# A change to a kernel

A Trainium2 kernel in raw Bass. Each change is traced through the code before it is run; then its result is given, and at the end why.

## The inputs

From the reference program:

~~~python
kernel_name = 'mk_gnn_resnorm_d1_gnn_r8_120e50'
_drawn_inputs = setup_inputs
def setup_inputs(seed: int=0):
    np.random.seed(seed)
    _w = jnp.asarray
    def _rec_inputs():
        import jax
        import jax.numpy as jnp
        _gk = jax.random.key(seed)
        x = -0.000202 + 1 * jax.random.normal(jax.random.fold_in(_gk, 1), (6250, 128), jnp.float32)
        src = jax.random.randint(jax.random.fold_in(_gk, 2), (100000,), 0, 6250, jnp.int32)
        dst = jnp.minimum((6250 * jax.random.uniform(jax.random.fold_in(_gk, 3), (100000,)) ** 2.0).astype(jnp.int32), 49999)
        _o = jnp.argsort(dst, stable=True)
        src = src[_o]
        dst = dst[_o]
        edge_attr_128 = -8.16379e-05 + 0.999858 * jax.random.normal(jax.random.fold_in(_gk, 12), (100000, 128), jnp.float32)
        return (x, src, dst, edge_attr_128)
    x, src, dst, edge_attr_128 = _rec_inputs()
    def _L0_gnn_setup():
        import jax, jax.numpy as jnp
        import numpy as np
        N, E, D = (6250, 100000, 128)
        SLOPE = 0.2
        key = jax.random.key(seed)
        ks = jax.random.split(key, 8)
        x = jax.random.normal(ks[0], (N, D), dtype=jnp.float32)
        alpha = jax.random.normal(ks[1], (E, D), dtype=jnp.float32)
        Wl = jax.random.normal(ks[2], (D, D), dtype=jnp.float32) / np.sqrt(D).astype(np.float32)
        bl = jax.random.normal(ks[3], (D,), dtype=jnp.float32) * 0.01
        Wr = jax.random.normal(ks[4], (D, D), dtype=jnp.float32) / np.sqrt(D).astype(np.float32)
        br = jax.random.normal(ks[5], (D,), dtype=jnp.float32) * 0.01
        src = jax.random.randint(ks[6], (E,), 0, N, dtype=jnp.int64)
        dst = jax.random.randint(ks[7], (E,), 0, N, dtype=jnp.int64)
        return {'x': x, 'alpha': alpha, 'Wl': Wl, 'bl': bl, 'Wr': Wr, 'br': br, 'src': src, 'dst': dst}
    _L0_gnn_all = _L0_gnn_setup()
    _L0_gnn_in = {k: v for k, v in _L0_gnn_all.items() if k in ('Wl', 'bl', 'Wr', 'br')}
    del _L0_gnn_all
    return {'x': x, 'src': src, 'dst': dst, 'edge_attr_128': edge_attr_128, 'L0_gnn_Wl': _L0_gnn_in['Wl'], 'L0_gnn_bl': _L0_gnn_in['bl'], 'L0_gnn_Wr': _L0_gnn_in['Wr'], 'L0_gnn_br': _L0_gnn_in['br']}
def setup_inputs(seed=0):
    import zlib
    import numpy as np
    out = dict(_drawn_inputs(seed))
    spreads = {}
    factors = {'L0_gnn_bl': 8.0, 'L0_gnn_br': 8.0}
    for name, (base, spread) in spreads.items():
        noise = np.random.default_rng([zlib.crc32(name.encode()), seed]).standard_normal(out[name].shape)
        drawn = base * np.exp(spread * noise) if base else spread * noise
        out[name] = jnp.asarray(drawn.astype(out[name].dtype))
    for name, factor in factors.items():
        out[name] = (out[name] * factor).astype(out[name].dtype)
    return out
~~~

## The kernel

This version passes the check below. Parts that the changes do not touch are left out, as marked.

~~~python
def build_gnn_layer(nc, x, src, dst, edge_attr, w_left, b_left, w_right, b_right, out):
    from contextlib import ExitStack
    import concourse.bass as bass
    from concourse import mybir
    f32, i32, bf16 = mybir.dt.float32, mybir.dt.int32, mybir.dt.bfloat16
    ALU = mybir.AluOpType
    ACT = mybir.ActivationFunctionType
    EngineType = mybir.EngineType
    P = 128
    N, D = x.shape
    E = src.shape[0]
    BLOCKS = -(-N // P)
    ROWS_LAST = N - (BLOCKS - 1) * P
    WIDE = 4
    CHUNKS = -(-E // (8 * P)) * 8
    SHORT = CHUNKS * P - E
    CR, SR = CHUNKS // 8, SHORT // 8
    SPLIT = SHORT * (P - 1)
    PAIRS = CHUNKS + BLOCKS - 1
    STEPS = PAIRS // WIDE
    PR = PAIRS // 8
    GE = WIDE * P
    ROW = 2 * D
    SLOTS = 8
    ATTRS = 5
    LINES = 5
    EDGES = 8
    FIRST = 6
    FRONT = 16
    BIG = 1.0e38
    SLOPE = 0.2
    EPS = 1.0e-5
    TINY = 1.0e-15
    FAR = 16384.0
    CW = 2 * P + 1
    CH = 7
    QUAD = 4
    EARLY = 3
    SHARED = 8
    MOST = 4
    QUADS = -(-BLOCKS // QUAD)
    ACC = (BLOCKS + WIDE - 1) * P
    SPARE = ACC
    RECIP = [STEPS - 7, STEPS - 5, STEPS - 4, STEPS - 3, STEPS - 2, STEPS - 1, STEPS]
    READY = [(CH * (c + 1) + CHUNKS - 2) // WIDE for c in range(CH)]
    assert all(a > b for a, b in zip(RECIP, READY))
    assert D == P and SHORT % 8 == 0 and PAIRS % 8 == 0 and BLOCKS % CH == 0
    assert CR <= P and PR <= P and ROWS_LAST < P and SPLIT + (CHUNKS - SHORT) * P == E
    rows_dram = nc.dram_tensor("gather_rows", [N, ROW], f32, kind="Internal").ap()
    chunk_dram = nc.dram_tensor("chunk_rows", [CHUNKS, CW], i32, kind="Internal").ap()
    line_dram = nc.dram_tensor("step_lines", [STEPS, 5 * GE], bf16, kind="Internal").ap()
    ctx = ExitStack()
    with ctx:
        def sb(name, shape, dt=f32):
            return ctx.enter_context(nc.sbuf_tensor(name, shape, dt))
        def pb(name, shape=(P, 512), dt=f32):
            return ctx.enter_context(nc.psum_tensor(name, list(shape), dt))
        def sem(name):
            return ctx.enter_context(nc.semaphore(name))
        right = sb("right", [P, BLOCKS, 3, D], bf16)
        right_f = right[:, :, :, :].rearrange("p b h d -> p (b h d)")
        recip = right_f[:, 0:2 * BLOCKS * D].bitcast(f32)
        xT_all = right_f[:, BLOCKS * D:3 * BLOCKS * D].bitcast(f32).rearrange("p (b d) -> p b d", b=BLOCKS)
        acc = sb("acc", [P, 2, ACC + 4])
        table = acc[:, :, :].rearrange("p c n -> p (c n)")[:, 0:BLOCKS * ROW].rearrange("p (b c) -> p b c", b=BLOCKS)
# ... lines 66 to 76 left out
        B = sb("B", [P, 3, GE])
# ... lines 78 to 81 left out
        ex = sb("ex", [P, 2, 2, WIDE, D])
        step_t = sb("step_t", [P, STEPS * 4], i32)
        step_pe = sb("step_pe", [33, STEPS + 4, 8], i32)
        ident = sb("ident", [P, P])
        minus = sb("minus", [P, P])
# ... lines 87 to 89 left out
        iota_n = sb("iota_n", [P, P])
        iota_p = sb("iota_p", [P, P], i32)
        node = sb("node", [P, P], bf16)
        n2 = sb("n2", [P, P])
        total = sb("total", [P, P])
        n_part = sb("n_part", [P, P])
        node_h = sb("node_h", [P, P], bf16)
        node_c = sb("node_c", [P, 1])
        eight_i = sb("eight_i", [P, 8], i32)
        eight_f = sb("eight_f", [P, 8])
        bias = sb("bias", [P, 2, D])
        both = sb("both", [P, 1, D])
        none = sb("none", [1, 1], i32)
        eps = sb("eps", [P, 1])
        tiny = sb("tiny", [P, 1])
        chunk_at = sb("chunk_at", [PR, 8], i32)
        small = sb("small", [PR, 16, 8])
        small_i = sb("small_i", [PR, 4, 8], i32)
        step_f = sb("step_f", [PR, 4, 2, 4])
        step_i = sb("step_i", [PR, 4, 2, 4], i32)
        stats = sb("stats", [P, CH, 6])
        mv = sb("mv", [P, 2, CH, 2])
        logs = sb("logs", [P, 2, CH])
        rstd = sb("rstd", [P, 2, CH])
        shift = sb("shift", [P, 2, CH])
        flat = lambda a: a.rearrange("p s i d -> p (s i d)")
        w_in = flat(ex[:, 0, :, :, :])[:, 0:2 * D].rearrange("p (h d) -> p h d", h=2)
        wT = flat(ex[:, 1, :, :, :])[:, 0:2 * D]
        attr_f, xg_f = flat(attr[:, :, :, :]), flat(xg[:, :, :, :])
        iota_i = xg_f[:, 0:PAIRS].bitcast(i32)
        iota_f = xg_f[:, 1024:1024 + PAIRS]
        hits = xg_f[0:CR, 3072:3072 + PAIRS].bitcast(bf16).rearrange("p (a k) -> p a k", a=2)
        pair_i = attr_f[0:PR, 0:8 * CW].bitcast(i32).rearrange("p (t c) -> p t c", t=8)
        dst_f = flat(ex[:, 0, :, :, :])[0:PR, :].rearrange("p (t e) -> p t e", t=8)
        dst_rows = xg_f[0:CR, 6656:7680].bitcast(i32).rearrange("p (j e) -> p j e", j=8)
        prev_dst = dst_rows[:, :, 0]
        src_f = xg_f[0:PR, 2048:3072].rearrange("p (t e) -> p t e", t=8)
        lines = xg_f[0:PR, 5120:5120 + 5 * GE].bitcast(bf16).rearrange("p (s h e) -> p s h e", s=2, h=5)
        diff = onehot[0:PR, 0:2, :, :].rearrange("p a i n -> p (a i) n")
        rel2 = B[0:PR, 0:2, :].rearrange("p a e -> p (a e)").rearrange("p (t e) -> p t e", t=8)
        sq = s[0:PR, :, :, :].rearrange("p a i d -> p a (i d)")
        halves = lambda a: a.rearrange("p (s j) e -> p s (j e)", s=2)
        y = attr_f[:, 0:2 * CH * D].rearrange("p (c b d) -> p c b d", c=2, b=CH)
        ps_u = [pb("ps_u0"), pb("ps_u1")]
        ps_sT = pb("ps_sT")
        ps_q = pb("ps_q")
        ps_z = pb("ps_z")
        ps_w = pb("ps_w", (P, 2, 512))
        ps_F = pb("ps_F")
        ps_x = [ps_z, ps_F]
        ps_left = [ps_sT, ps_u[0]]
        ps_right = [ps_u[1][:, :], ps_q[:, :], ps_w[:, 0, :], ps_w[:, 1, :]]
        ps_wT = ps_q
        ps_count = ps_w
        ps_col = ps_w[:, 1, 400:408]
        ps_t = [ps_z, ps_F]
        ps_y = [(ps_u[0][:, :], ps_u[1][:, :]), (ps_sT[:, :], ps_q[:, :]),
                (ps_z[:, :], ps_F[:, :]), (ps_w[:, 0, :], ps_w[:, 1, :])]
        c_set = sem("c_set"); c_id = sem("c_id"); c_iota = sem("c_iota"); c_done = sem("c_done"); node_ok = sem("node_ok"); p_in = sem("p_in"); none_ok = sem("none_ok")
        w_in_s = sem("w_in_s"); b_in_s = sem("b_in_s"); x_in = [sem(f"x_in{i}") for i in range(CH)]
        chunks_out = sem("chunks_out"); hits_ok = sem("hits_ok");
        col_ps = sem("col_ps"); at_ok = sem("at_ok"); pair_in = sem("pair_in"); srcf_ok = sem("srcf_ok")
        rel_ok = sem("rel_ok"); sq_ok = sem("sq_ok"); high_ok = sem("high_ok"); t_ps = sem("t_ps"); src_sb = sem("src_sb"); lines_ok = sem("lines_ok")
        lines_out = sem("lines_out"); more_out = sem("more_out"); step_ok = sem("step_ok"); step_in = sem("step_in")
        right_ps = sem("right_ps"); r_ok = sem("r_ok"); rv_ok = sem("rv_ok"); zero_ok = sem("zero_ok"); edge_set = sem("edge_set"); wT_ps = sem("wT_ps"); wT_sb = sem("wT_sb")
        xT_ps = sem("xT_ps"); xT_sb = sem("xT_sb"); h_ps = sem("h_ps"); left_ok = sem("left_ok"); high_r = sem("high_r"); mid_ps = sem("mid_ps"); mid_r = sem("mid_r"); low_ps = sem("low_ps"); bias_ok = sem("bias_ok"); edge_ok = sem("edge_ok");
        rows_out = [sem(f"rows_out{i}") for i in range(QUADS)]; dv = sem("dv"); const_ok = sem("const_ok")
        spare_ok = sem("spare_ok")
        attr_in = [sem(f"attr_in{i}") for i in range(ATTRS)]
        line_in = [sem(f"line_in{i}") for i in range(LINES)]
        edge_in = [sem(f"edge_in{i}") for i in range(EDGES)]
        rows_in = [sem(f"rows_in{i}") for i in range(SLOTS)]
        q_ps = sem("q_ps"); qT_ps = sem("qT_ps"); oh_ok = sem("oh_ok"); ohT_ok = sem("ohT_ok")
        u_ps = sem("u_ps"); v_ok = sem("v_ok"); s_ok = sem("s_ok"); sT_ps = sem("sT_ps")
        F_ok = sem("F_ok"); B_ok = sem("B_ok"); z_ok = sem("z_ok"); gap_ok = sem("gap_ok"); fixed = sem("fixed"); had_ok = sem("had_ok")
        z_ps = sem("z_ps"); e_ok = sem("e_ok"); e2_ok = sem("e2_ok"); factor_ok = sem("factor_ok"); msg_ok = sem("msg_ok")
        sums_ps = sem("sums_ps"); kept = sem("kept"); rest_ok = sem("rest_ok")
        xf_in = [sem(f"xf_in{i}") for i in range(CH)]
        ratio_ok = sem("ratio_ok"); recip_ok = sem("recip_ok"); near_ok = sem("near_ok"); log_ok = sem("log_ok"); yv_ok = sem("yv_ok"); o_ps = sem("o_ps"); shift_ok = sem("shift_ok")
        stats_ok = sem("stats_ok"); rstd_ok = sem("rstd_ok"); y_ok = sem("y_ok"); var_ok = sem("var_ok"); logs_ok = sem("logs_ok")
        out_s = [sem("out_s0"), sem("out_s1")]
        xf = [xg[:, c, :, :].rearrange("p i d -> p (i d)")[:, 0:CH * D]
              .rearrange("p (b d) -> p b d", b=CH) for c in range(CH)]
        SURE = "the tables are counted on the chip from dst, whose values are nodes"
        def regs(engine, at, tops):
            loaded = nc.values_load_multi_w_load_instructions(
                at, engines=[engine], min_val=0, max_val=max(tops), skip_runtime_bounds_check_because=SURE)[1]
            return [nc.s_assert_within(a, min_val=0, max_val=b, skip_runtime_bounds_check_because=SURE)
                    for a, b in zip(loaded, tops)]
        LAST = (SPARE, BLOCKS * P, P, BLOCKS * P)
        def has(k):
            return 0 <= k < STEPS
        block = ctx.enter_context(nc.Block())
        @block.sync
        def _(sp):
            sp.dma_start(w_in[:, 0, :], w_left).then_inc(w_in_s, 16)
            sp.dma_start(w_in[:, 1, :], w_right).then_inc(w_in_s, 16)
            for c in range(CH):
# ... lines 188 to 196 left out
                if c == 0:
                    for h, b_in in ((0, b_left), (1, b_right)):
                        sp.dma_start(bias[:, h, :], b_in.rearrange("(a n) -> a n", a=1).broadcast_to([P, D])).then_inc(b_in_s, 16)
                if c == 1:
                    sp.dma_start(chunk_dram[0:SHORT, 0:P], bass.AP(src.tensor, 0, [[P - 1, SHORT], [1, P]])).then_inc(chunks_out, 16)
# ... lines 202 to 210 left out
            for q in range(QUADS):
                sp.wait_ge(left_ok, q + 1)
                b0, b1 = q * QUAD, min((q + 1) * QUAD, BLOCKS - 1)
                if q == QUADS - 1:
                    sp.dma_start(rows_dram[last128:N, :], table[0:ROWS_LAST, BLOCKS - 1, :]).then_inc(rows_out[q], 16)
                else:
                    sp.dma_start(rows_dram[b0 * P:b1 * P, :].rearrange("(b p) c -> p b c", p=P),
                                 table[:, b0:b1, :]).then_inc(rows_out[q], 16)
# ... lines 219 to 222 left out
            sp.wait_ge(zero_ok, 1)
            sp.dma_start(step_pe[32:33, 0:STEPS, 0:4].rearrange("a (p s) c -> a p s c", s=2), step_i[:, 1, :, :]).then_inc(step_in, 16)
            sp.dma_start(step_pe[32:33, 4:STEPS + 4, 4:8].rearrange("a (p s) c -> a p s c", s=2), step_i[:, 2, :, :])\
                .then_inc(step_in, 16)
            sp.wait_ge(step_in, 64)
            def attr_of(k):
                first = regs(EngineType.SP, step_t[0:1, 4 * k:4 * k + 4], (E - P,) * 4)
                if k >= ATTRS:
                    sp.wait_ge(v_ok, k - ATTRS + 1)
                for i in range(WIDE):
                    sp.dma_start(attr[:, k % ATTRS, i, :], edge_attr[bass.ds(first[i], P), :])\
                        .then_inc(attr_in[k % ATTRS], 16)
            def edge_of(k):
                if k >= EDGES:
                    sp.wait_ge(q_ps, k - EDGES + 1)
                    sp.wait_ge(qT_ps, k - EDGES + 1)
                if k < FIRST:
                    sp.dma_start(edge[2:6, k, :], lines[k // 2:k // 2 + 1, k % 2, 1:5, :]).then_inc(edge_in[k], 16)
                else:
                    sp.dma_start(edge[2:6, k % EDGES, :], line_dram[k:k + 1, GE:5 * GE].rearrange("a (r e) -> (a r) e", r=4))\
                        .then_inc(edge_in[k % EDGES], 16)
            def line_of(k):
                if k >= LINES:
                    sp.wait_ge(B_ok, k - LINES + 1)
                sp.dma_start(line[:, k % LINES, 0:GE], line_dram[k:k + 1, 0:GE].broadcast_to([P, GE]))\
                    .then_inc(line_in[k % LINES], 16)
# ... lines 249 to 256 left out
            attr_of(1)
            sp.dma_start(line_dram[2 * FRONT:STEPS].rearrange("(p s) c -> p (s c)", s=2),
                         lines[FRONT:PR].rearrange("p s h e -> p (s h e)")).then_inc(more_out, 16)
            attr_of(2)
            sp.wait_ge(lines_out, 16)
            for k in range(STEPS):
                if k == 6:
                    sp.wait_ge(more_out, 16)
                line_of(k)
                if FIRST <= k + 4 < STEPS:
                    edge_of(k + 4)
                if has(k + 3):
                    attr_of(k + 3)
            for c in range(CH):
                b0, b1 = c * CH, min((c + 1) * CH, BLOCKS - 1)
                sp.wait_ge(msg_ok, STEPS - SLOTS + 1 + c)
                if c == CH - 1:
                    sp.dma_start(xf[c][0:ROWS_LAST, CH - 1, :], x[(BLOCKS - 1) * P:N, :]).then_inc(xf_in[c], 16)
# ... lines 275 to 288 left out
        def _(pool):
            nc.gpsimd.memset(ident[:, :], 0.0).then_inc(c_id, 1)
            nc.gpsimd.iota(iota_i, [[1, 8], [8, PR]], base=0, channel_multiplier=0).then_inc(c_iota, 1)
            nc.gpsimd.iota(eight_i[:, :], [[1, 8]], base=0, channel_multiplier=8).then_inc(c_iota, 1)
            pool.wait_ge(c_id, 1)
            nc.gpsimd.affine_select(out=ident[:, :], in_=ident[:, :], compare_op=ALU.not_equal, fill=1.0,
                                    base=0, pattern=[[-1, P]], channel_multiplier=1).then_inc(c_id, 1)
            nc.gpsimd.memset(x_all[:, BLOCKS - 1, :], 0.0).then_inc(c_set, 1)
            nc.gpsimd.memset(edge[:, :, :], 1.0).then_inc(edge_set, 1)
            pool.wait_ge(c_id, 2)
            n_c = [0]
            def after(ins):
                n_c[0] += 1
                ins.then_inc(c_done, 1)
                pool.wait_ge(c_done, n_c[0])
            G = nc.gpsimd
            G.tensor_scalar(minus[:, :], ident[:, :], -1.0, None, ALU.mult).then_inc(c_set, 1)
# ... lines 306 to 316 left out
            G.tensor_scalar(node[:, :], total[:, :], node_c[:, 0:1], ident[:, 5:6], ALU.add, ALU.add).then_inc(node_ok, 1)
            pool.wait_ge(c_set, 2)
            G.tensor_copy(minus_b[:, :], minus[:, :]).then_inc(node_ok, 1)
            pool.wait_ge(chunks_out, 96)
            pool.wait_ge(at_ok, 1)
            for t in range(8):
                pool.indirect_dma_start(
                    out=pair_i[:, t, :], out_offset=None, in_=chunk_dram,
                    in_offset=bass.IndirectOffsetOnAxis(ap=chunk_at[:, t:t + 1], axis=0),
                ).then_inc(pair_in, 16)
            pool.wait_ge(src_sb, 2)
            for q in range(QUADS):
                pool.wait_ge(rows_out[q], 16)
            for k in range(STEPS):
                if k == 5:
                    pool.wait_ge(lines_out, 16)
                    pool.wait_ge(more_out, 16)
                    for i in range(FIRST):
                        pool.wait_ge(edge_in[i], 16)
                if k >= SLOTS:
                    pool.wait_ge(msg_ok, k - SLOTS + 1)
                for i in range(WIDE):
                    pool.indirect_dma_start(
                        out=xg[:, k % SLOTS, i, :], out_offset=None, in_=rows_dram,
                        in_offset=bass.IndirectOffsetOnAxis(ap=srcT[:, k * WIDE + i:k * WIDE + i + 1], axis=0),
                    ).then_inc(rows_in[k % SLOTS], 16)
            for c in range(CH):
                cols = slice(c * CH * P, (c + 1) * CH * P)
                pool.wait_ge(recip_ok, c + 1)
                G.tensor_tensor(acc[:, 1, cols], acc[:, 1, cols], recip[:, cols], ALU.mult).then_inc(near_ok, 1)
                G.tensor_tensor(acc[:, 0, cols], acc[:, 0, cols], recip[:, cols], ALU.mult).then_inc(near_ok, 1)
        @block.tensor
        def _(pe):
            pe.wait_ge(c_id, 2)
            pe.wait_ge(c_set, 1)
            pe.wait_ge(w_in_s, 32)
            for h in range(2):
                nc.tensor.transpose(ps_wT[:, h * D:(h + 1) * D], w_in[:, h, :], ident[:, :]).then_inc(wT_ps, 1)
            def flip(q):
                blocks = range(q * QUAD, min((q + 1) * QUAD, BLOCKS))
                c = blocks[-1] // CH
                pe.wait_ge(x_in[c], 16 + 16 * (c == CH - 1))
                if q >= 2:
                    pe.wait_ge(xT_sb, q - 1)
                for b in blocks:
                    last = nc.tensor.transpose(ps_x[q % 2][:, (b % QUAD) * P:(b % QUAD + 1) * P],
                                               x_all[:, b, :], ident[:, :])
                last.then_inc(xT_ps, 1)
            def left(q):
                pe.wait_ge(xT_sb, q + 1)
                if q >= 2:
                    pe.wait_ge(left_ok, q - 1)
                n = min(QUAD, BLOCKS - q * QUAD)
                for i in range(n):
                    last = nc.tensor.matmul(ps_left[q % 2][:, i * D:(i + 1) * D], xT_all[:, q * QUAD + i, :],
                                            wT[:, 0:D], start=(i == 0), stop=(i == n - 1), skip_group_check=True)
                last.then_inc(h_ps, 1)
            def right_of(q):
                if q == 1:
# ... lines 376 to 380 left out
                if q >= 4 + SHARED:
                    pe.wait_ge(rv_ok, q - 3 - SHARED)
                n = min(QUAD, BLOCKS - q * QUAD)
                for i in range(n):
                    last = nc.tensor.matmul(ps_right[q % 4][:, i * D:(i + 1) * D], xT_all[:, q * QUAD + i, :],
                                            wT[:, D:2 * D], start=(i == 0), stop=False, skip_group_check=True)
                last.then_inc(right_ps, 1)
            def less(q, h):
                if h == 0:
                    pe.wait_ge(high_r, q + 1)
                else:
                    pe.wait_ge(mid_r, q + 1)
                n = min(QUAD, BLOCKS - q * QUAD)
                nc.tensor.matmul(ps_right[q % 4][:, 0:n * D], minus_b[:, :], right[:, q * QUAD:q * QUAD + n, h, :],
                                 start=False, stop=(h == 1), skip_group_check=True).then_inc(mid_ps if h == 0 else low_ps, 1)
            def rights(t):
                if t < QUADS:
                    right_of(t)
                if 0 <= t - 1 < QUADS:
                    less(t - 1, 0)
                if 0 <= t - 2 < QUADS:
                    less(t - 2, 1)
            def across(tile, t0, bank):
                for t in range(4):
                    last = nc.tensor.transpose(bank[:, t * PR:(t + 1) * PR], tile[:, t0 + t, :], ident[0:PR, 0:PR])
                last.then_inc(t_ps, 1)
            flip(0)
            flip(1)
            pe.wait_ge(wT_sb, 1)
            for q in range(QUADS):
# ... lines 411 to 413 left out
                if q == 2:
                    pe.wait_ge(hits_ok, 8)
                    for t in range(8):
                        last = nc.tensor.matmul(ps_col[0:PR, t:t + 1], hits[:, 1, t * PR:(t + 1) * PR], ones_b[0:CR, 0:1],
                                                start=(t == 0), stop=(t == 7), skip_group_check=True)
                    last.then_inc(col_ps, 1)
            pe.wait_ge(xT_sb, QUADS)
            pe.wait_ge(srcf_ok, 1)
# ... lines 422 to 436 left out
            def opening(c):
                pe.wait_ge(xf_in[c], 16 + 16 * (c == CH - 1))
                if c == 0:
                    pe.wait_ge(v_ok, STEPS)
                if c == 1:
                    pe.wait_ge(z_ok, STEPS)
                    pe.wait_ge(oh_ok, STEPS)
                if c == 2:
                    pe.wait_ge(msg_ok, STEPS)
                if c == 3:
                    pe.wait_ge(kept, STEPS)
                if c >= 4:
                    pe.wait_ge(y_ok, c - 3)
                    pe.wait_ge(yv_ok, c - 3)
                for bank, b0, n in zip(ps_y[c % 4], (0, QUAD), (QUAD, CH - QUAD)):
                    nc.tensor.matmul(bank[:, 0:n * D], ident[:, :], xf[c][:, b0:b0 + n, :], start=True, stop=False)
            def products(c):
                pe.wait_ge(ratio_ok, c + 1)
                for bank, b0, n in zip(ps_y[c % 4], (0, QUAD), (QUAD, CH - QUAD)):
                    for i in range(n):
                        at = (c * CH + b0 + i) * P
                        last = nc.tensor.matmul(bank[:, i * D:(i + 1) * D], acc[:, 1, at:at + P],
                                                minus[:, :], start=False, stop=(i == n - 1))
                last.then_inc(o_ps, 1)
            def body(k):
                if has(k + 3) or has(k - 1):
                    numbers = regs(EngineType.PE, step_pe[32:33, k + 3, :], (BLOCKS - 1,) * 4 + ((WIDE - 1) * P,) * 4)
                    at, place = numbers[0:4], numbers[4:8]
                if has(k + 1):
                    pe.wait_ge(s_ok, k + 2)
                    if k >= 0:
                        pe.wait_ge(z_ok, k + 1)
                    for i in range(WIDE):
                        last = nc.tensor.transpose(ps_sT[:, i * P:(i + 1) * P], s[:, (k + 1) % 2, i, :], ident[:, :])
                    last.then_inc(sT_ps, 1)
                if has(k + 3):
                    u, j = ps_u[(k + 3) % 2], (k + 3) % SLOTS
# ... lines 474 to 478 left out
                    for i in range(WIDE):
                        for h in range(3):
                            last = nc.tensor.matmul(u[:, i * D:(i + 1) * D], onehotT[:, (k + 3) % 2, i * P:(i + 1) * P],
                                                    right[:, bass.ds(at[i], 1), h, :].rearrange("p a d -> p (a d)"),
                                                    start=False, stop=(i == WIDE - 1 and h == 2))
                    last.then_inc(u_ps, 1)
                if has(k + 4):
                    j = (k + 4) % EDGES
# ... lines 487 to 492 left out
                if has(k):
# ... lines 494 to 496 left out
                    for i in range(WIDE):
                        last = nc.tensor.transpose(ps_z[:, i * D:(i + 1) * D], z[:, k % 2, i * P:(i + 1) * P], ident[:, :])
                    last.then_inc(z_ps, 1)
                if has(k - 1):
                    if k == STEPS:
# ... lines 502 to 507 left out
                    for c in range(2):
                        for i in range(WIDE):
                            columns = ps_w[:, c, 0:P] if i == 0 else ps_w[:, c, bass.ds(place[i], P)]
                            last = nc.tensor.matmul(columns, ex[:, (k - 1) % 2, c, i, :], onehot[:, (k - 1) % 3, i, :],
                                                    start=(i == 0), stop=(i == WIDE - 1), skip_group_check=True)
                    last.then_inc(sums_ps, 1)
                if has(k + 1):
                    j = (k + 1) % EDGES
                    pe.wait_ge(ohT_ok, min(k + 5, STEPS))
                    if k >= 0 and not has(k + 4):
                        pe.wait_ge(oh_ok, k + 1)
                    for i in range(WIDE):
                        last = nc.tensor.matmul(ps_q[:, i * P:(i + 1) * P], edge[:, j, i * P:(i + 1) * P], node[:, :],
                                                start=(i == 0), stop=(i == WIDE - 1), skip_group_check=True)
                    last.then_inc(q_ps, 1)
                if k == STEPS - 2:
                    opening(0)
# ... lines 525 to 531 left out
        def _(act):
# ... lines 533 to 545 left out
            def turned(q):
                n = min(QUAD, BLOCKS - q * QUAD)
                act.wait_ge(xT_ps, q + 1)
                nc.scalar.activation(xT_all[:, q * QUAD:q * QUAD + n, :],
                                     ps_x[q % 2][:, 0:n * P].rearrange("p (i n) -> p i n", i=n),
                                     ACT.Copy).then_inc(xT_sb, 1)
            def piece(q, h):
                n = min(QUAD, BLOCKS - q * QUAD)
                if h == 0:
                    act.wait_ge(right_ps, q + 1)
                elif h == 1:
                    act.wait_ge(mid_ps, q + 1)
                else:
                    act.wait_ge(low_ps, q + 1)
                nc.scalar.activation(right[:, q * QUAD:q * QUAD + n, h, :],
                                     ps_right[q % 4][:, 0:n * D].rearrange("p (i d) -> p i d", i=n), ACT.Copy)\
                    .then_inc((high_r, mid_r, r_ok)[h], 1)
            def pieces(t):
                if t < QUADS:
                    piece(t, 0)
                if 0 <= t - 1 < QUADS:
                    piece(t - 1, 1)
                if 0 <= t - 2 < SHARED:
                    piece(t - 2, 2)
# ... lines 570 to 584 left out
            def body(k):
                if has(k):
                    places[k] = regs(EngineType.Activation, step_t[96:97, 4 * k:4 * k + 4], LAST)
                if has(k + 4):
                    act.wait_ge(qT_ps, k + 5)
                    if k >= -2:
                        act.wait_ge(u_ps, k + 3)
                    nc.scalar.activation(onehotT[:, (k + 4) % 2, :], ps_q[:, :], ACT.Relu, bias=ones[:, 0:1], scale=-1.0)\
                        .then_inc(ohT_ok, 1)
                if has(k):
# ... lines 595 to 602 left out
                    nc.scalar.activation(gap[:, k % 2:k % 2 + 1], B[:, (k - 1) % 3, GE - 1:GE], ACT.Relu,
                                         bias=B[:, k % 3, 0:1], scale=-1.0).then_inc(gap_ok, 1)
                    act.wait_ge(e_ok, k + 1)
                    nc.scalar.activation(ps_z[:, :], ps_z[:, :], ACT.Exp).then_inc(e2_ok, 1)
                if has(k - 1):
# ... lines 608 to 610 left out
                    for c in range(2):
                        nc.scalar.activation(ps_w[:, c, bass.ds(at, 1)], ps_w[:, c, bass.ds(at, 1)], ACT.Identity,
                                             bias=had[:, c, :]).then_inc(fixed, 1)
                if has(k + 1):
                    act.wait_ge(q_ps, k + 2)
                    if k >= 2:
                        act.wait_ge(sums_ps, k - 1)
                    nc.scalar.activation(onehot[:, (k + 1) % 3, :, :].rearrange("p i n -> p (i n)"), ps_q[:, :], ACT.Relu,
                                         bias=ones[:, 0:1], scale=-1.0).then_inc(oh_ok, 1)
                if has(k - 1):
                    act.wait_ge(fixed, 2 * k)
# ... lines 622 to 637 left out
            def recips(c):
                cols = slice(c * CH * P, (c + 1) * CH * P)
                nc.scalar.activation(recip[:, cols], acc[:, 0, cols], ACT.Ln, bias=tiny[:, 0:1]).then_inc(log_ok, 1)
                act.wait_ge(log_ok, c + 1)
                nc.scalar.activation(recip[:, cols], recip[:, cols], ACT.Exp, scale=-1.0).then_inc(recip_ok, 1)
            act.wait_ge(step_in, 64)
            act.wait_ge(const_ok, 1)
            act.wait_ge(spare_ok, 1)
            for q in range(QUADS):
                act.wait_ge(rows_out[q], 16)
            for k in range(-4, STEPS + 1):
                body(k)
                for c in range(CH):
                    if RECIP[c] == k:
                        act.wait_ge(u_ps, min(k + 2, STEPS))
                        act.wait_ge(kept, k)
                        recips(c)
            for c in range(CH):
                act.wait_ge(var_ok, c + 1)
                if c >= 2:
                    act.wait_ge(shift_ok, c - 1)
                nc.scalar.activation(logs[:, c % 2, :], mv[:, c % 2, :, 1], ACT.Ln, bias=eps[:, 0:1]).then_inc(logs_ok, 1)
                act.wait_ge(logs_ok, c + 1)
                if c >= 2:
                    act.wait_ge(y_ok, c - 1)
                    act.wait_ge(yv_ok, c - 1)
                nc.scalar.activation(rstd[:, c % 2, :], logs[:, c % 2, :], ACT.Exp, scale=-0.5).then_inc(rstd_ok, 1)
                act.wait_ge(rstd_ok, c + 1)
                act.wait_ge(shift_ok, c + 1)
                if c >= 2:
                    act.wait_ge(out_s[c % 2], 16 * (c // 2))
                for b in range(MOST):
                    last = nc.scalar.activation(y[:, c % 2, b, :], ps_y[c % 4][b // QUAD][:, (b % QUAD) * D:(b % QUAD + 1) * D],
                                                ACT.Identity, bias=shift[:, c % 2, b:b + 1], scale=rstd[:, c % 2, b:b + 1])
                last.then_inc(y_ok, 1)
        @block.vector
        def _(dve):
            n_dv = [0]
            def chained(ins):
                n_dv[0] += 1
                ins.then_inc(dv, 1)
                dve.wait_ge(dv, n_dv[0])
            V = nc.vector
            V.memset(none[:, :], -1).then_inc(none_ok, 1)
            V.memset(eps[:, :], EPS)
            V.memset(tiny[:, :], TINY)
            V.memset(ones[:, :], 1.0)
# ... lines 685 to 691 left out
            def block_of(dest, i_tile, source, parts):
                chained(V.tensor_scalar(i_tile[0:parts, 0, :], source, 0, None, ALU.max))
                chained(V.tensor_scalar(i_tile[0:parts, 1, :], i_tile[0:parts, 0, :], 7, None, ALU.arith_shift_right))
                chained(V.tensor_copy(dest, i_tile[0:parts, 1, :]))
            row = lambda i: small[:, i, :]
            def left(q):
                n = min(QUAD, BLOCKS - q * QUAD)
                dve.wait_ge(h_ps, q + 1)
                if q == 0:
                    dve.wait_ge(b_in_s, 32)
                    V.tensor_tensor(both[:, 0, :], bias[:, 0, :], bias[:, 1, :], ALU.add).then_inc(bias_ok, 1)
                    dve.wait_ge(bias_ok, 1)
                V.tensor_tensor(left_all[:, q * QUAD:q * QUAD + n, :], ps_left[q % 2][:, 0:n * D].rearrange("p (i d) -> p i d", i=n),
                                both[:, :, :].broadcast_to([P, n, D]), ALU.add).then_inc(left_ok, 1)
            dve.wait_ge(p_in, 80)
            block_of(small[0:CR, 0, :], small_i, prev_dst, CR)
            chained(V.tensor_tensor(small[0:CR, 1, :], eight_f[0:CR, :], small[0:CR, 0, :], ALU.add))
            for j in range(8):
                if j == 0:
                    V.tensor_scalar(hits[:, 0, :], iota_f[0:CR, :], small[0:CR, 1, 0:1], None, ALU.is_ge).then_inc(hits_ok, 1)
                else:
                    dve.wait_ge(hits_ok, j)
                    V.scalar_tensor_tensor(out=hits[:, j % 2, :], in0=iota_f[0:CR, :], scalar=small[0:CR, 1, j:j + 1],
# ... lines 715 to 733 left out
            for q in range(3, QUADS):
                left(q)
                if q == 5:
                    V.memset(step_pe[32:33, 0:4, 4:8], 0)
                    V.memset(step_pe[32:33, STEPS:STEPS + 4, 0:4], 0).then_inc(zero_ok, 1)
            chained(V.memset(lines[:, :, 4, :], 0.0))
            V.tensor_copy(lines[:, :, 4, :].rearrange("p s (j e) -> p s j e", j=4)[:, :, :, P - 1], two(row(7))).then_inc(lines_ok, 1)
            V.memset(stats[:, :, :], 0.0).then_inc(lines_ok, 1)
            V.memset(B[:, 2, GE - 1:GE], -BIG).then_inc(edge_ok, 1)
            dve.wait_ge(pair_in, 128)
# ... lines 744 to 774 left out
            for q in range(SHARED, QUADS):
                n = min(QUAD, BLOCKS - q * QUAD)
                dve.wait_ge(low_ps, q + 1)
                V.tensor_copy(right[:, q * QUAD:q * QUAD + n, 2, :], ps_right[q % 4][:, 0:n * D].rearrange("p (i d) -> p i d", i=n))\
                    .then_inc(rv_ok, 1)
            dve.wait_ge(edge_ok, 1)
            dve.wait_ge(step_in, 64)
            for q in range(QUADS):
                dve.wait_ge(rows_out[q], 16)
            V.memset(acc[:, :, SPARE:SPARE + 4], 0.0).then_inc(spare_ok, 1)
            dve.wait_ge(spare_ok, 1)
            def ratio(c):
                cols = slice(c * CH * P, (c + 1) * CH * P)
                dve.wait_ge(near_ok, 2 * c + 2)
                V.scalar_tensor_tensor(out=acc[:, 1, cols], in0=acc[:, 0, cols], scalar=-2.0, in1=acc[:, 1, cols],
                                       op0=ALU.add, op1=ALU.mult).then_inc(ratio_ok, 1)
            def body(k):
                if has(k):
                    dve.wait_ge(line_in[k % LINES], 16 * (k // LINES + 1))
                    dve.wait_ge(sT_ps, k + 1)
                    if k >= 1:
                        dve.wait_ge(B_ok, k)
                    V.tensor_tensor_scan(ps_F[:, :], line[:, k % LINES, 0:GE], ps_sT[:, :],
                                         B[:, (k - 1) % 3, GE - 1:GE], ALU.add, ALU.max).then_inc(F_ok, 1)
                if has(k + 1):
                    dve.wait_ge(v_ok, k + 2)
                    V.scalar_tensor_tensor(out=s[:, (k + 1) % 2, :, :].rearrange("p i d -> p (i d)"),
                                           in0=v[:, :], scalar=SLOPE, in1=v[:, :],
                                           op0=ALU.mult, op1=ALU.max).then_inc(s_ok, 1)
                if has(k):
                    dve.wait_ge(F_ok, k + 1)
                    if k >= 2:
                        dve.wait_ge(gap_ok, k - 1)
                    V.tensor_tensor_scan(B[:, k % 3, ::-1], line[:, k % LINES, GE:0:-1], ps_F[:, ::-1], -BIG,
                                         ALU.add, ALU.max).then_inc(B_ok, 1)
                    dve.wait_ge(B_ok, k + 1)
                    if k >= 2:
                        dve.wait_ge(z_ps, k - 1)
                    V.tensor_tensor(z[:, k % 2, :], ps_sT[:, :], B[:, k % 3, :], ALU.subtract).then_inc(z_ok, 1)
                if has(k - 1):
                    if k == STEPS:
                        for c in range(EARLY):
                            ratio(c)
                    dve.wait_ge(e2_ok, k)
                    if k >= 3:
                        dve.wait_ge(sums_ps, k - 2)
                    V.tensor_tensor(ex[:, (k - 1) % 2, 1, :, :], ps_z[:, :].rearrange("p (i d) -> p i d", i=WIDE),
                                    xg[:, (k - 1) % SLOTS, :, 0:D], ALU.mult).then_inc(msg_ok, 1)
                if has(k + 2):
                    j = (k + 2) % ATTRS
                    dve.wait_ge(attr_in[j], 64 * ((k + 2) // ATTRS + 1))
                    dve.wait_ge(u_ps, k + 3)
                    if k >= -1:
                        dve.wait_ge(s_ok, k + 2)
                    V.tensor_tensor(v[:, :], ps_u[(k + 2) % 2][:, :], attr[:, j, :, :].rearrange("p i d -> p (i d)"),
                                    ALU.mult).then_inc(v_ok, 1)
            for k in range(-2, STEPS + 1):
                body(k)
            def shifted(c):
                dve.wait_ge(rstd_ok, c + 1)
                if c >= 2:
                    dve.wait_ge(y_ok, c - 1)
                    dve.wait_ge(yv_ok, c - 1)
                V.scalar_tensor_tensor(out=shift[:, c % 2, :], in0=mv[:, c % 2, :, 0], scalar=-1.0,
                                       in1=rstd[:, c % 2, :], op0=ALU.mult, op1=ALU.mult).then_inc(shift_ok, 1)
            def some(c):
                dve.wait_ge(shift_ok, c + 1)
                if c >= 2:
                    dve.wait_ge(out_s[c % 2], 16 * (c // 2))
                for b in range(MOST, CH):
                    last = V.tensor_scalar(y[:, c % 2, b, :], ps_y[c % 4][b // QUAD][:, (b % QUAD) * D:(b % QUAD + 1) * D],
                                           rstd[:, c % 2, b:b + 1], shift[:, c % 2, b:b + 1], ALU.mult, ALU.add)
                last.then_inc(yv_ok, 1)
            for c in range(CH):
                dve.wait_ge(o_ps, c + 1)
                if c >= 1:
                    dve.wait_ge(var_ok, c)
                for b in range(CH):
                    last = V.bn_stats(stats[:, b, :], ps_y[c % 4][b // QUAD][:, (b % QUAD) * D:(b % QUAD + 1) * D])
                last.then_inc(stats_ok, 1)
                if c + EARLY < CH:
                    ratio(c + EARLY)
                if c >= 1:
                    shifted(c - 1)
                dve.wait_ge(stats_ok, c + 1)
                if c >= 2:
                    dve.wait_ge(logs_ok, c - 1)
                    dve.wait_ge(shift_ok, c - 1)
                for b in range(CH):
                    last = V.bn_aggr(mv[:, c % 2, b, :], stats[:, b, :])
                last.then_inc(var_ok, 1)
                if c >= 1:
                    some(c - 1)
            shifted(CH - 1)
            some(CH - 1)
_OUTS = [((6250, 128), "float32")]
def kernel(x, src, dst, edge_attr_128, L0_gnn_Wl, L0_gnn_bl, L0_gnn_Wr, L0_gnn_br):
    import numpy as np
    import concourse.bacc as bacc
    from concourse import mybir
    from concourse.bass_utils import run_bass_kernel_spmd
    nc = bacc.Bacc("TRN2", target_bir_lowering=False, num_devices=1)
    given = {"x_in": x, "src_in": src, "dst_in": dst, "edge_attr_in": edge_attr_128, "w_left": L0_gnn_Wl,
             "b_left": L0_gnn_bl, "w_right": L0_gnn_Wr, "b_right": L0_gnn_br}
    arrays = {n: np.ascontiguousarray(a) for n, a in given.items()}
    args = [nc.dram_tensor(n, a.shape, mybir.dt.from_np(a.dtype), kind="ExternalInput").ap()
            for n, a in arrays.items()]
    out = nc.dram_tensor("out", (6250, 128), mybir.dt.float32, kind="ExternalOutput").ap()
    build_gnn_layer(nc, *args, out)
    r = run_bass_kernel_spmd(nc, [arrays], core_ids=[0])
    return r.results[0]["out"]
~~~

## The check

Each version is built for the chip and then run in the instruction-level simulator with its race detector on. The run must end, and the outputs must be finite and agree with the reference within bounds. A version can fail by a data race, a semaphore race, a deadlock, NaN or inf, wrong values, a read of memory that it has not written, or a refusal by the build. The simulator fills memory that was never written with NaN and refuses most reads of bytes that still belong to an earlier tile. The race detector takes semaphore waits and drains, with what follows from them, as order. Queue order serves between TensorE's matmuls and transposes, except in the row-tile case below; on another engine it does not order a compute instruction's write after an earlier compute instruction's read, whatever the distance. It also counts as data races, when nothing orders them, two engines on one PSUM bank and 32-partition quadrant, reads included; two matmuls from different row tiles of one tiling mode into one bank and quadrant; and two Pool instructions in which different Q7 cores both read or both write the same 16 partitions, the cores being counted from each operand's start partition. A wait on an engine's compute instruction covers its earlier compute instructions. Most reads of SBUF or PSUM bytes last written under another tensor's name are refused, padding included.

## Change 1, to the kernel above

~~~diff
--- before.py
+++ after.py
@@ -35,13 +35,13 @@
     CW = 2 * P + 1
     CH = 7
     QUAD = 4
-    EARLY = 3
     SHARED = 8
-    MOST = 4
+    MOST = 5
     QUADS = -(-BLOCKS // QUAD)
     ACC = (BLOCKS + WIDE - 1) * P
     SPARE = ACC
-    RECIP = [STEPS - 7, STEPS - 5, STEPS - 4, STEPS - 3, STEPS - 2, STEPS - 1, STEPS]
+    RECIP = [STEPS - 10, STEPS - 8, STEPS - 6, STEPS - 5, STEPS - 3, STEPS - 1, STEPS]
+    RATIO = [STEPS - 3, STEPS - 2, STEPS - 1]
     READY = [(CH * (c + 1) + CHUNKS - 2) // WIDE for c in range(CH)]
     assert all(a > b for a, b in zip(RECIP, READY))
     assert D == P and SHORT % 8 == 0 and PAIRS % 8 == 0 and BLOCKS % CH == 0
@@ -108,7 +108,6 @@
         step_f = sb("step_f", [PR, 4, 2, 4])
         step_i = sb("step_i", [PR, 4, 2, 4], i32)
         stats = sb("stats", [P, CH, 6])
-        mv = sb("mv", [P, 2, CH, 2])
         logs = sb("logs", [P, 2, CH])
         rstd = sb("rstd", [P, 2, CH])
         shift = sb("shift", [P, 2, CH])
@@ -145,6 +144,7 @@
         ps_t = [ps_z, ps_F]
         ps_y = [(ps_u[0][:, :], ps_u[1][:, :]), (ps_sT[:, :], ps_q[:, :]),
                 (ps_z[:, :], ps_F[:, :]), (ps_w[:, 0, :], ps_w[:, 1, :])]
+        mv = [hi[:, (CH - QUAD) * D:(CH - QUAD) * D + 2 * CH].rearrange("p (b s) -> p b s", b=CH) for lo, hi in ps_y]
         c_set = sem("c_set"); c_id = sem("c_id"); c_iota = sem("c_iota"); c_done = sem("c_done"); node_ok = sem("node_ok"); p_in = sem("p_in"); none_ok = sem("none_ok")
         w_in_s = sem("w_in_s"); b_in_s = sem("b_in_s"); x_in = [sem(f"x_in{i}") for i in range(CH)]
         chunks_out = sem("chunks_out"); hits_ok = sem("hits_ok");
@@ -343,6 +343,10 @@
             for c in range(CH):
                 cols = slice(c * CH * P, (c + 1) * CH * P)
                 pool.wait_ge(recip_ok, c + 1)
+                if c == 0:
+                    pool.wait_ge(s_ok, RATIO[0] + 1)
+                else:
+                    pool.wait_ge(ratio_ok, c)
                 G.tensor_tensor(acc[:, 1, cols], acc[:, 1, cols], recip[:, cols], ALU.mult).then_inc(near_ok, 1)
                 G.tensor_tensor(acc[:, 0, cols], acc[:, 0, cols], recip[:, cols], ALU.mult).then_inc(near_ok, 1)
         @block.tensor
@@ -656,7 +660,7 @@
                 act.wait_ge(var_ok, c + 1)
                 if c >= 2:
                     act.wait_ge(shift_ok, c - 1)
-                nc.scalar.activation(logs[:, c % 2, :], mv[:, c % 2, :, 1], ACT.Ln, bias=eps[:, 0:1]).then_inc(logs_ok, 1)
+                nc.scalar.activation(logs[:, c % 2, :], mv[c % 4][:, :, 1], ACT.Ln, bias=eps[:, 0:1]).then_inc(logs_ok, 1)
                 act.wait_ge(logs_ok, c + 1)
                 if c >= 2:
                     act.wait_ge(y_ok, c - 1)
@@ -801,6 +805,8 @@
                     V.scalar_tensor_tensor(out=s[:, (k + 1) % 2, :, :].rearrange("p i d -> p (i d)"),
                                            in0=v[:, :], scalar=SLOPE, in1=v[:, :],
                                            op0=ALU.mult, op1=ALU.max).then_inc(s_ok, 1)
+                    if k in RATIO[0:2]:
+                        ratio(RATIO.index(k))
                 if has(k):
                     dve.wait_ge(F_ok, k + 1)
                     if k >= 2:
@@ -811,10 +817,9 @@
                     if k >= 2:
                         dve.wait_ge(z_ps, k - 1)
                     V.tensor_tensor(z[:, k % 2, :], ps_sT[:, :], B[:, k % 3, :], ALU.subtract).then_inc(z_ok, 1)
+                    if k == RATIO[2]:
+                        ratio(2)
                 if has(k - 1):
-                    if k == STEPS:
-                        for c in range(EARLY):
-                            ratio(c)
                     dve.wait_ge(e2_ok, k)
                     if k >= 3:
                         dve.wait_ge(sums_ps, k - 2)
@@ -835,7 +840,7 @@
                 if c >= 2:
                     dve.wait_ge(y_ok, c - 1)
                     dve.wait_ge(yv_ok, c - 1)
-                V.scalar_tensor_tensor(out=shift[:, c % 2, :], in0=mv[:, c % 2, :, 0], scalar=-1.0,
+                V.scalar_tensor_tensor(out=shift[:, c % 2, :], in0=mv[c % 4][:, :, 0], scalar=-1.0,
                                        in1=rstd[:, c % 2, :], op0=ALU.mult, op1=ALU.mult).then_inc(shift_ok, 1)
             def some(c):
                 dve.wait_ge(shift_ok, c + 1)
@@ -852,8 +857,8 @@
                 for b in range(CH):
                     last = V.bn_stats(stats[:, b, :], ps_y[c % 4][b // QUAD][:, (b % QUAD) * D:(b % QUAD + 1) * D])
                 last.then_inc(stats_ok, 1)
-                if c + EARLY < CH:
-                    ratio(c + EARLY)
+                if c + len(RATIO) < CH:
+                    ratio(c + len(RATIO))
                 if c >= 1:
                     shifted(c - 1)
                 dve.wait_ge(stats_ok, c + 1)
@@ -861,7 +866,7 @@
                     dve.wait_ge(logs_ok, c - 1)
                     dve.wait_ge(shift_ok, c - 1)
                 for b in range(CH):
-                    last = V.bn_aggr(mv[:, c % 2, b, :], stats[:, b, :])
+                    last = V.bn_aggr(mv[c % 4][:, b, :], stats[:, b, :])
                 last.then_inc(var_ok, 1)
                 if c >= 1:
                     some(c - 1)
~~~

### Trace

1. The diff, hunk by hunk:
 - Constants: `EARLY` goes, `MOST` 4 → 5, new `RECIP`, new `RATIO = [STEPS-3, STEPS-2, STEPS-1]`.
 - The SBUF tensor `mv` goes.
 - `mv` becomes four PSUM views, one in the `hi` bank of each `ps_y` pair.
 - Pool tail: added waits on `s_ok` (c = 0) and `ratio_ok` (c ≥ 1) before the multiplies of `acc` by `recip`.
 - ScalarE: the Ln reads `mv[c % 4][:, :, 1]`.
 - VectorE body: `ratio(0)`, `ratio(1)` after the `s` write at RATIO[0:2], `ratio(2)` after the `z` write; the three at k == STEPS go.
 - `shifted`, the tail `ratio` and `bn_aggr` take the new names.

2. Numbers. N = 6250 gives BLOCKS = 49. CHUNKS = 784, PAIRS = 832, STEPS = 208. READY = (7(c+1) + 782)//4 = 197, 199, 200, 202, 204, 206, 207. The new RECIP = 198, 200, 202, 203, 205, 207, 208. Each entry exceeds its READY, so the assert holds. RATIO = 205, 206, 207.

3. Does an earlier `recips` read unfinished `acc`? Block b is last touched by pair 783 + b at the latest. For c = 0, b = 6: pair 789, step 197. `act.wait_ge(kept, 198)` covers steps 0..197. For c = 3, b = 27: pair 810, step 202, and kept 203 covers it. The last, c = 6, waits for kept 208. Later steps work on higher columns, as far as the printed lines show; the lines that raise `kept` are left out. The counts match.

4. Does `recip` overwrite a part of `right` that a matmul still reads? One block of `right` is 384 bf16. One recip chunk is 896 fp32, or 1792 bf16. Chunk 0 reaches block 4, whose last step is at most pair 787, step 196. `act.wait_ge(u_ps, min(k + 2, STEPS))` at k = 198 asks for 200. Chunk 1 ends at bf16 3584, block 9, step at most 198, against u_ps 202. Chunk 5 ends at 10752, in block 27, step 202, against 208. The `u_ps` wait closes it.

5. Can the moved ratios hang? `ratio(0)` at k = 205 waits for near_ok 2. Pool needs recip_ok 1 (ScalarE at k = 198) and `s_ok` RATIO[0]+1 = 206, which VectorE raises at k = 204 (s_ok reaches k + 2), earlier in its queue. Pool's last gather waits for msg_ok 200, raised in body 200. `ratio(1)` at k = 206 needs near_ok 4: Pool needs ratio_ok 1 and recip_ok 2 (k = 200). `ratio(2)` at k = 207 needs near_ok 6, ratio_ok 2 and recip_ok 3 (k = 202). ScalarE reaches these without any of VectorE's bodies from 205 on. Tail c = 0 runs `ratio(3)`: near_ok 8, with ratio_ok 3 already raised. Tail c = 3 runs `ratio(6)`, needing recip_ok 7 from k = 208, which ScalarE finishes before its own tail. No cycle appears.

6. Are the moved ratios ordered on data? Pool writes `acc[:, 1, cols]` and `acc[:, 0, cols]`, each raising near_ok; `ratio` waits for 2c + 2, so both have landed. PE's `products(c)` waits for ratio_ok c + 1. Pool's next chunk is in other columns. The semaphores have one raising engine each.

7. Does the PSUM `mv` fit, and is it legal? `(CH - QUAD) * D` = 384, 14 columns, so 384..397 of 512: inside one bank. The opening and products of the `hi` bank write 0..383, so they never cover it. `bn_aggr` writes fp32 there, and the Trainium skill's PSUM page allows VectorE a 4-byte write. `shifted` has one PSUM tensor input, `mv`, with `rstd` in SBUF. Every read of `mv[c % 4]` follows `bn_aggr(c)` under the same tensor names: Ln after var_ok c + 1, `shifted` after rstd_ok c + 1, which follows the Ln.

8. Is `mv` reused too early? `mv[0]` is written at c = 0 and 4. `bn_aggr(4)` waits for logs_ok 3 and shift_ok 3, and readers of chunk 0 precede both. `opening(4)` waits for y_ok 1 and yv_ok 1, behind all accesses to that bank for chunk 0.

9. Does the Ln on the `hi` bank of chunk c meet another engine? After `bn_aggr(c)` VectorE runs `some(c-1)` on bank pair (c-1)%4, then `bn_stats(c+1)` on pair (c+1)%4, then `ratio` in SBUF. `shifted(c)` waits for rstd_ok c + 1. PE's opening of c + 4 is gated. For c = 0 the Ln is in ps_u1 and VectorE is in ps_sT/ps_q. Those are separate banks, so the Ln is safe.

10. Does `MOST = 5` keep the two normalising loops in separate banks? ScalarE: `for b in range(MOST)` reads `ps_y[c % 4][b // QUAD]`. With b = 0..3 that is `lo`; b = 4 gives 4 // 4 = 1, the `hi` bank, columns 0..127. VectorE: `for b in range(MOST, CH)` reads b = 5, 6, the `hi` bank, columns 128..383. With 4 the split had been lo for ScalarE and hi for VectorE. Now, for c = 0, both read ps_u1 on all four quadrants.

11. Is there an order between these reads? ScalarE waits for rstd_ok 1 and shift_ok 1, then reads. VectorE's `some(0)`, in tail trip c = 1 after `bn_aggr(1)`, waits for shift_ok 1. Neither waits for the other's completion: y_ok 1 is first awaited by VectorE in `shifted(2)` (c - 1 = 1), and yv_ok 1 by ScalarE before the rstd of c = 2. Could VectorE's path imply y_ok 1 indirectly? Before `some(0)` it waits for o_ps 2, var_ok 1, near_ok 10, rstd_ok 1 and stats_ok 2. o_ps 2 comes from `products(1)`, whose opening waits for z_ok and oh_ok; near_ok 10 comes from recip_ok 5 and ratio_ok 4. None follows ScalarE's y writes. In the other direction, ScalarE reads b = 4 right after shift_ok 1 and its own four instructions, with no wait on yv_ok.

12. Middle trip, c = 3: pair (ps_w 0, ps_w 1). ScalarE's block 4 and VectorE's blocks 5, 6 share ps_w bank 1. The `out_s[1]` wait at 16 is for chunk 1's output and orders nothing between them. Last trip, c = 6: ps_F, and `some(6)` follows only shift_ok 7. The same missing edge occurs in all seven trips. The `y` destinations are disjoint, so the clash is only in the bank, but the Trainium skill's PSUM page says that two engines reading one bank and quadrant at once collide even at disjoint columns.

13. Weighing. The moved waits are live, RECIP clears its bounds, and the PSUM `mv` is legal and ordered. The remaining fault is the unordered ScalarE and VectorE pair in the `hi` bank, first met at chunk 0 in ps_u1. The detector judges by waits, so it does not depend on timing. The forecast is a data race, a PSUM bank conflict.

Verdict before the run: it fails with a data race (chance of passing: 4 in 100).

### Result

The version failed with a data race.

~~~text
PsumBankConflict: PSUM bank conflict (core 0): Activation READ(ps_u1) and the earlier DVE READ(ps_u1) both use PSUM bank 1, partitions 0-31, and nothing orders them: the earlier instruction is DVE instruction #1369 and engine Activation is only synchronized with DVE instructions through #1360.
Prior Instruction I-62068 : DVE TensorScalarPtr out=[dt.float32@attr_set+768:[[2560, 128], [1, 128]]] in=[dt.float32@ps_u1_set+256:[[512, 128], [1, 128]], dt.float32@rstd_set+6:[[14, 128], [1, 1]], dt.float32@shift_set+6:[[14, 128], [1, 1]]] op0=AluOpType.mult reverse0=False op1=AluOpType.add reverse1=False apply_transpose=False is_tensor_scalar_addr=False is_scalar_tensor_tensor=False is_tensor_tensor_scan=False negate_second_output=False  update:S[yv_ok]++1
Current Instruction I-57830 : ACT Activation out=[dt.float32@attr_set+512:[[2560, 128], [1, 128]]] in=[dt.float32@ps_u1_set:[[512, 128], [1, 128]], dt.float32@shift_set+4:[[14, 128], [1, 1]], dt.float32@rstd_set+4:[[14, 128], [1, 1]], 0] func=ActivationFunctionType.Identity  update:S[y_ok]++1
~~~

## Trying a fix

Steps 10 and 11 found it: DVE #1369 is `some(0)` at block 6 (`ps_u1_set+256`, `rstd_set+6`), the Activation is block 4 (`attr_set+512`), known only through #1360. `MOST = 5` needs an edge; `y_ok` before VectorE's reads supplies it in all seven trips.

~~~diff
--- before.py
+++ after.py
@@ -844,4 +844,5 @@
                                        in1=rstd[:, c % 2, :], op0=ALU.mult, op1=ALU.mult).then_inc(shift_ok, 1)
             def some(c):
+                dve.wait_ge(y_ok, c + 1)
                 dve.wait_ge(shift_ok, c + 1)
                 if c >= 2:
~~~

`y_ok` c + 1 follows ScalarE's fifth block, so VectorE's blocks 5 and 6 come after it in the shared bank. No cycle appears: ScalarE's block loop needs `var_ok` and `shift_ok` c + 1, both raised before `some(c)`, and otherwise only its own `logs_ok` and `rstd_ok` and earlier chunks' `shift_ok`, `y_ok`, `yv_ok` and output. `MOST` and the PSUM `mv` stay. The remaining risk is a later tail conflict that the first stop hid, or one in left-out output lines. Chance of passing: 90 in 100.

The patched version passed the check.

The run confirms the added order: the wait on `y_ok` in `some` cures the fault in the simulator; the patched version was not run on a chip. `MOST = 5` and the PSUM `mv` stay. It gives up the overlap of VectorE's blocks 5 and 6 with all five ScalarE blocks of a chunk, though only block 4 shares their bank. The `y_ok` wait in `shifted` is now redundant.

## Why change 1 failed

The check's rule decides: two engines on one PSUM bank and 32-partition quadrant need an order, reads included. `MOST` equal to `QUAD` had kept the loops in separate banks, so no wait was needed. A chip would be harmed when the reads overlap: the Trainium skill's PSUM page has them raise `PSUM_COLLISION` and mostly return wrong data. This kernel on a chip: not run.

The trace in hindsight. The forecast was right; steps 10 and 11 decided it, and both hold. Step 12 is wrong in one clause: `some(6)` does not follow only `shift_ok` 7, since it also waits for `out_s[0]` at 48. That wait is for an earlier chunk's output and does not order the reads of chunk 6.

Steps 3 to 5 rest partly on left-out lines, those that raise `kept` and parts of `body`. The patched version keeps the new RECIP and RATIO, the Pool waits and `mv` in PSUM, and it passes with one wait added. That settles those doubts for the check and not for a chip.

To carry over. When a constant that splits per-block work between two engines changes, recompute which PSUM bank each index falls in. If both engines now touch one bank and quadrant, look for waits that order them, directly or through another engine, even for reads of disjoint columns.
